# A change to a kernel

A Trainium2 kernel in raw Bass. Each change is traced through the code before it is run; then its result is given, and at the end why.

## The kernel

This version passes the check below. Parts that the changes do not touch are left out, as marked.

~~~python
from contextlib import ExitStack
import concourse.bass as bass
from concourse import mybir
F32 = mybir.dt.float32
F32R = mybir.dt.float32r
ALU = mybir.AluOpType
ACT = mybir.ActivationFunctionType
P = 128
BANK = 512
EPS = 1e-5
GATE_MIN = 0.25
LOG1P_TERMS = 9
FC2_LAG = 3
HID_RING = 4
SLOT_CHANS = 16
SLOTS = 2
def adaln_block(nc, x, log_tau, log_dt, mix, D, n1w, n1b, n2w, n2b, fc1_w, fc1_b, fc2_w, fc2_b,
                w0, w1, w2, fbias, cond, wmod, out):
    B, T, C = x.shape
    N = mix.shape[1]
    HID = fc1_w.shape[0]
    G = T // P
    KB = C // P
    MB = HID // P
    HALF = P // 2
    TILES = G * B
    NMOD = wmod.shape[1] // C
    MOD_BANKS = NMOD * C // BANK
    SA, CA, GA, SB, CB, GB, GAB2 = range(NMOD + 1)
    BANK_CHANS = BANK // TILES
    CONV_BANKS = C // BANK_CHANS
    assert N == HALF and B * C == 2 * BANK and KB == 2 and G % 4 == 0 and 2 * HALF == P
    top = slice(0, HALF)
    bot = slice(HALF, P)
    with ExitStack() as ctx:
        def tile(stack, name, shape, dt=F32, side="left"):
            return stack.enter_context(nc.sbuf_tensor(name, shape, dt, side=side))
        def sem(name):
            return ctx.enter_context(nc.semaphore(name))
# ... lines 40 to 86 left out
        conv = ExitStack()
        zh = tile(conv, "zh", [P, G, B, C])
        toep = tile(conv, "toep", [P, SLOTS, SLOT_CHANS, HALF])
        early = ExitStack()
        z = tile(early, "z", [P, 2, B, C], side="right")
# ... lines 92 to 123 left out
        ps = ctx.enter_context(nc.psum_tensor("ps", [P, 8, BANK], F32))
        acc, f1, tr, fo = (ps[:, 2 * i:2 * i + 2, :] for i in range(4))
        def by_batch(pair):
            return pair.rearrange("p a n -> p (a n)").rearrange("p (b c) -> p b c", c=C)
        mod_d = nc.dram_tensor("mod_d", (B, NMOD + 1, C), F32, kind="Internal").ap()
        toep_d = nc.dram_tensor("toep_d", (HALF, C, HALF), F32, kind="Internal").ap()
# ... lines 130 to 134 left out
        x_in = [sem("x_in0"), sem("x_in1")]
        toep_in = [sem(f"toep_in{s}") for s in range(SLOTS)]
        fc_in = [sem("fc_in0"), sem("fc_in1")]
        xr_in, stored = [sem("xr_in0"), sem("xr_in1")], sem("stored")
# ... lines 139 to 150 left out
            sem("bn_both"), sem("parts_both"), sem("mv_both"), sem("ve_both"), sem("rstd_both"), sem("nmr_both"))
        bn_done = [sem("bn_x1"), sem("bn_x2")]
        parts_done = [sem("parts_x1"), sem("parts_x2")]
        mv_done = [sem("mv_x1"), sem("mv_x2")]
        ve_done = [sem("ve_x1"), sem("ve_x2")]
        rstd_done = [sem("rstd_x1"), sem("rstd_x2")]
        nmr_done = [sem("nmr_x1"), sem("nmr_x2")]
        z_done, za_done, h_done, zh_done = sem("z_done"), sem("za_done"), sem("h_done"), sem("zh_done")
        z_mm, st_done, carried, y_mul, y_mm, y_added = sem("z_mm"), sem("st_done"), sem("carried"), sem("y_mul"), sem("y_mm"), sem("y_added")
        conv_mm, conv_added, p_added = sem("conv_mm"), sem("conv_added"), sem("p_added")
        wt_tr, wt_hi, wt_lo = sem("wt_tr"), sem("wt_hi"), sem("wt_lo")
        zn_done, zn_tr, gT_done, g_split = sem("zn_done"), sem("zn_tr"), sem("gT_done"), sem("g_split")
        fc1_mm, gelu_done, hid_split, fc2_mm = sem("fc1_mm"), sem("gelu_done"), sem("hid_split"), sem("fc2_mm")
        g_hi_done, hid_hi_done, f_hi_done = sem("g_hi_done"), sem("hid_hi_done"), sem("f_hi_done")
        s1_done, s2_done, xg_done, x2_done = sem("s1_done"), sem("s2_done"), sem("xg_done"), sem("x2_done")
        zf_done, zf_tr, fT_done, f_split, f_mm = sem("zf_done"), sem("zf_tr"), sem("fT_done"), sem("f_split"), sem("f_mm")
        fb_done, tanh_done, gated, out_done = sem("fb_done"), sem("tanh_done"), sem("gated"), sem("out_done")
        def live(k):
            return not isinstance(k, int) or 0 <= k < G
        def after(k):
            return not isinstance(k, int) or k >= 0
        def sweep(eng, step, first, last, full_from, full_to):
            for t in range(first, full_from):
                step(t, t % 2)
            with eng.Fori(full_from // 2, (full_to + 1) // 2) as pair:
                for par in range(2):
                    step(pair * 2 + par, par)
            for t in range(full_to + 1, last + 1):
                step(t, t % 2)
        def kinds(t):
            return slice(0 if live(t + 2) else 1, 2 if live(t) else 1)
        FIRST_STEPS = dict(first=-2, last=G + 1, full_from=2, full_to=G - 3)
        FIRST_STEPS_LEFT = dict(FIRST_STEPS, first=2)
        STEPS = dict(first=-1, last=G + 1, full_from=2, full_to=G - 3)
        def group(t, k):
            return t[:, k, :, :] if isinstance(k, int) else t[:, bass.ds(k, 1), :, :].rearrange("p o b c -> p (o b) c")
        def dram_group(t, k):
            return t[k, :, :, :] if isinstance(k, int) else t[bass.ds(k, 1), :, :, :].rearrange("o p b c -> (o p) b c")
        def conv_chans(n):
            return slice(n * BANK_CHANS, (n + 1) * BANK_CHANS)
        def over_batches(t):
            return t.unsqueeze(1).to_broadcast([P, B, C])
        def column(v):
            return v.rearrange("(k p) -> p k", p=P)
        def spread(v, parts):
            return v.unsqueeze(0).to_broadcast([parts, v.shape[0]])
        POOL_TABLES = 14
        N_SP = LOG1P_TERMS + 9
        FC1_BANKS = KB * HID // BANK
        WEIGHT_BANKS = FC1_BANKS + MB * C // BANK
        assert 2 * WEIGHT_BANKS <= CONV_BANKS
        def weight_bank_at(n):
            return n // 2 if n % 2 and n // 2 < WEIGHT_BANKS else None
        block = ctx.enter_context(nc.Block())
        def weight_banks(fc1, fc2):
            banks = [fc1[:, k, q * BANK:(q + 1) * BANK] for k in range(KB) for q in range(HID // BANK)]
            return banks + [fc2[:, 2 * q:2 * q + 2, :].rearrange("p m c -> p (m c)") for q in range(MB // 2)]
        @block.sync
        def _(sp):
            def load_x(k, par):
                if not isinstance(k, int):
                    sp.wait_ge(x_in[par], (k - par) * 8)
                elif k >= 2:
                    sp.wait_ge(x_in[par], k // 2 * 16)
                sp.dma_start(group(h, k), dram_group(x_g, k)).then_inc(x_in[par], 16)
            with nc.allow_non_contiguous_dma(reason="columns of a few hundred words, once"):
                w = wmod.rearrange("(k p) n -> p k n", p=P)
                sp.dma_start(wm[:, :, 0:BANK], w[:, :, 0:BANK]).then_inc(wmod_a_in, 16)
                for dup in range(2):
                    sp.dma_start(mixn[:, :, dup, :], mix.rearrange("(k p) n -> p k n", p=P)).then_inc(mix_in, 16)
                sp.dma_start(wm[:, :, BANK:NMOD * C], w[:, :, BANK:NMOD * C]).then_inc(wmod_in, 16)
                load_x(0, 0)
                load_x(1, 1)
                sp.dma_start(n1w_t[:, :], spread(n1w, P)).then_inc(norm1_in, 16)
                sp.dma_start(n1b_t[:, :], spread(n1b, P)).then_inc(norm1_in, 16)
                sp.dma_start(dcol[:, 0, :], column(D)).then_inc(norm1_in, 16)
                sp.dma_start(dcol[:, 1, :], column(n1w)).then_inc(norm1_in, 16)
                sp.dma_start(drow[HALF:HALF + 1, :], spread(D, 1)).then_inc(norm1_in, 16)
            for i, w in enumerate((w0, w1, w2)):
                sp.dma_start(wn[:, i, :, :], w.rearrange("(k p) n -> p k n", p=P)).then_inc(ffn_in, 16)
            load_x(2, 0)
            load_x(3, 1)
            def columns():
                sp.dma_start(b2r[:, :], spread(fc2_b, B)).then_inc(b2_in, 16)
                sp.dma_start(fb_t[:, :], spread(fbias, P)).then_inc(columns_in, 16)
                with nc.allow_non_contiguous_dma(reason="columns of a few hundred words, once"):
                    sp.dma_start(n2w_c[:, :], column(n2w)).then_inc(columns_in, 16)
                    sp.dma_start(n2b_c[:, :], column(n2b)).then_inc(columns_in, 16)
                    sp.dma_start(fc1b_c[:, :], column(fc1_b)).then_inc(columns_in, 16)
            def rows(q, t, s):
                src = bass.AP(tensor=mod_d.tensor, offset=q * C, ap=[[0, P], [(NMOD + 1) * C, B], [1, C]])
                sp.dma_start(t[:, :, :], src).then_inc(s, 16)
            sp.wait_ge(mod_a_rows, 1)
# ... lines 244 to 260 left out
            def store_toep(k):
                row = kpad[:, k, :]
                src = bass.AP(tensor=row.tensor, offset=row.offset + HALF - 1, ap=[row.ap[0], [-1, HALF], [1, HALF]])
                sp.dma_start(toep_d[:, k * P:(k + 1) * P, :].rearrange("s c t -> c s t"), src).then_inc(k_out, 16)
# ... lines 265 to 273 left out
            def load_toep(slot):
                ring = slot % SLOTS
                for half in range(2):
                    src = toep_d[:, slot * SLOT_CHANS:(slot + 1) * SLOT_CHANS, :]
                    sp.dma_start(toep[half * HALF:(half + 1) * HALF, ring, :, :], src).then_inc(toep_in[ring], 16)
            sp.wait_ge(k_out, 16 * KB)
            sp.wait_ge(wf_split, 1)
            sp.wait_ge(p_done, G // B)
            for slot in range(SLOTS):
                load_toep(slot)
            sp.wait_ge(y_added, G)
            def load_weights(q):
                if q >= 2:
                    sp.wait_ge(wt_tr, q - 1)
                if q < FC1_BANKS:
                    k, m = q // (MB // 4), q % (MB // 4) * 4
                    src = fc1_w.rearrange("(m p) c -> p m c", p=P)[:, m:m + 4, k * P:(k + 1) * P]
                    dst = w_raw[:, q % 2, :].rearrange("p (m c) -> p m c", m=4)
                else:
                    m = (q - FC1_BANKS) * 2
                    src = fc2_w.rearrange("(k p) n -> p k n", p=P)[:, :, m * P:(m + 2) * P]
                    dst = w_raw[:, q % 2, :].rearrange("p (k n) -> p k n", k=KB)
                sp.dma_start(dst, src).then_inc(fc_in[q % 2], 16)
            for q in range(2):
                load_weights(q)
            for n in range(CONV_BANKS):
                slot = (n + 1) * BANK_CHANS // SLOT_CHANS - 1 + SLOTS
                if (n + 1) * BANK_CHANS % SLOT_CHANS == 0 and slot < C // SLOT_CHANS:
                    sp.wait_ge(conv_mm, n + 1)
                    load_toep(slot)
                q = weight_bank_at(n)
                if q is not None and q + 2 < WEIGHT_BANKS:
                    load_weights(q + 2)
            def step(i, par):
                if live(i - 2):
                    sp.wait_ge(out_done, i - 1)
                    sp.dma_start(dram_group(out_g, i - 2), tb[:, :, :]).then_inc(stored, 16)
                if live(i):
                    if isinstance(i, int) and i == 0:
                        sp.wait_ge(conv_added, CONV_BANKS)
                    sp.dma_start(xr[:, par, :, :], dram_group(x_g, i)).then_inc(xr_in[par], 16)
            sweep(sp, step, **STEPS)
            sp.wait_ge(stored, 16 * G)
        @block.gpsimd
        def _(pool):
            steps = [0]
            def alone(ins):
                steps[0] += 1
                ins.then_inc(tables_set, 1)
                pool.wait_ge(tables_set, steps[0])
            def count(t, pattern, base):
                alone(pool.iota(t, pattern=pattern, base=base, channel_multiplier=0, allow_small_or_imprecise_dtypes=True))
            alone(pool.memset(ones[:, :], 1.0))
            pool.affine_select(out=ident[:, :], in_=ones[:, :], compare_op=ALU.is_equal, fill=0.0, base=0,
# ... lines 328 to 331 left out
            count(times[:, 3, 0:G], [[P, G]], 0)
            count(times[top, 1, :], [[-1, P]], P - 1)
            count(times[bot, 1, 0:HALF], [[-1, HALF]], HALF - 1)
            count(times[top, 2, :], [[1, P]], 1)
            count(times[bot, 2, HALF:P], [[1, HALF]], 1)
            alone(pool.memset(decay[bot, 1, HALF:P], 0.0))
            alone(pool.memset(e_y[bot, 0:HALF], 0.0))
            alone(pool.memset(kpad[:, :, :], 0.0))
            alone(pool.memset(f_all[bot, :, :], 1.0))
            alone(pool.memset(st[top, 0, :, :], 0.0))
            alone(pool.memset(gk[:, :, :], 0.0))
            assert steps[0] == POOL_TABLES
            def step(t, par):
                first = isinstance(t, int) and t == -1
                def modulate():
                    if first:
                        pool.wait_ge(a_in, 32)
                    pool.wait_ge(z_done, t + 2)
                    pool.tensor_tensor(z[:, 1 - par, :, :], z[:, 1 - par, :, :], a_t[:, :, :], ALU.mult).then_inc(za_done, 1)
                if live(t + 1) and not first:
                    modulate()
                if live(t + 2) or live(t):
                    pool.wait_ge(ve_both, t + 3)
                    pool.tensor_tensor(rstd[:, par, kinds(t), :], ve[:, kinds(t), :], mhalf[:, kinds(t), :], ALU.pow) \
                        .then_inc(rstd_both, 1)
                if first:
                    modulate()
                if live(t + 1):
                    pool.wait_ge(za_done, t + 2)
                    pool.tensor_tensor(group(h, t + 1), z[:, 1 - par, :, :], sa_t[:, :, :], ALU.add).then_inc(h_done, 1)
            sweep(pool, step, **FIRST_STEPS)
            def rsqrt(which, n, par):
                pool.wait_ge(ve_done[which], n)
                pool.tensor_tensor(rstd[:, par, which, :], ve[:, which, :], mhalf[:, which, :], ALU.pow) \
                    .then_inc(rstd_done[which], 1)
            pool.wait_ge(p_done, G // B)
            for n in range(CONV_BANKS):
                hc = h[:, :, :, conv_chans(n)]
                pool.wait_ge(conv_added, n + 1)
                pool.tensor_tensor(hc, hc, p_tab[:, :, conv_chans(n)].unsqueeze(2).to_broadcast([P, G, B, BANK_CHANS]),
                                   ALU.add).then_inc(p_added, 1)
            pool.wait_ge(gates_in, 48)
            def main(i, par):
# ... lines 375 to 385 left out
                if live(i):
                    if isinstance(i, int):
                        pool.wait_ge(xr_in[par], (i // 2 + 1) * 16)
                    elif par == 0:
                        pool.wait_ge(xr_in[0], i * 8 + 16)
                    else:
                        pool.wait_ge(xr_in[1], i * 8 + 8)
                    pool.tensor_tensor(xr[:, par, :, :], xr[:, par, :, :], gab2_t[:, :, :], ALU.add).then_inc(xg_done, 1)
            sweep(pool, main, **STEPS)
        @block.scalar
        def _(act):
            with nc.allow_non_contiguous_dma(reason="columns of a few hundred words, once"):
                for k in range(KB):
                    act.dma_start(condT[:, k, :], cond[:, k * P:(k + 1) * P].rearrange("b p -> p b")).then_inc(cond_in, 16)
                act.dma_start(logs[top, 0:1], log_tau.unsqueeze(1)).then_inc(logs_in, 16)
                act.dma_start(logs[bot, 0:1], log_tau.unsqueeze(1)).then_inc(logs_in, 16)
                act.dma_start(logs[:, 1:2], bass.AP(tensor=log_dt.tensor, offset=0, ap=[[0, P], [1, 1]])).then_inc(logs_in, 16)
            act.wait_ge(cond_in, 16 * KB)
            act.activation(sil[:, 0, :, :], condT[:, :, :], ACT.Exp, scale=-1.0).then_inc(cond_exp, 1)
            act.wait_ge(sp_step, 1)
            act.activation(spl[:, 1, :], spl[:, 0, :], ACT.Exp, scale=-1.0).then_inc(log_exp, 1)
            act.wait_ge(sp_step, N_SP)
            act.wait_ge(tables_set, POOL_TABLES)
            act.activation(decay[:, 0, :], times[:, 0, :], ACT.Exp, scale=nega[:, 0:1])
            act.activation(decay[top, 1, :], times[top, 1, :], ACT.Exp, scale=nega[top, 0:1])
            act.activation(decay[bot, 1, 0:HALF], times[bot, 1, 0:HALF], ACT.Exp, scale=nega[bot, 0:1])
            act.activation(decay[:, 2, 0:G], times[:, 3, 0:G], ACT.Exp, scale=nega[:, 0:1])
            act.activation(e_y[top, :], times[top, 2, :], ACT.Exp, scale=nega[top, 0:1])
            act.activation(e_y[bot, HALF:P], times[bot, 2, HALF:P], ACT.Exp, scale=nega[bot, 0:1]).then_inc(decay_done, 1)
            def normed(out_of, in_of, which, par, done):
                for b in range(B):
                    last = act.activation(out_of[:, b, :], in_of[:, b, :], ACT.Identity,
                                          bias=nmr[:, par, which, b:b + 1], scale=rstd[:, par, which, b:b + 1])
                last.then_inc(done, 1)
            def z_of(k, par):
                act.wait_ge(nmr_both, k + 1)
                if after(k - 2):
                    act.wait_ge(h_done, k - 1)
                normed(z[:, par, :, :], group(h, k), 0, par, z_done)
            def half_states_of(k, par):
                act.wait_ge(z_mm, k + 1)
                if after(k - 2):
                    act.wait_ge(y_mul, k - 1)
                act.copy(st[bot, par, :, :], by_batch(acc)[bot, :, :]).then_inc(st_done, 1)
            def zh_of(k, par):
                act.wait_ge(nmr_both, k + 3)
                normed(group(zh, k), group(h, k), 1, par, zh_done)
            def step(t, par):
                if live(t + 1):
                    z_of(t + 1, 1 - par)
                if live(t - 1):
                    half_states_of(t - 1, 1 - par)
                if live(t):
                    zh_of(t, par)
            def times_table(r):
                act.wait_ge(p_mm, r + 1)
                act.copy(p_tab[:, r * B:(r + 1) * B, :], by_batch((fo, tr)[r % 2])).then_inc(p_done, 1)
            z_of(0, 0)
            act.wait_ge(ffn_tr, 1)
            act.copy(wT[:, :, :, :].rearrange("p a k c -> p a (k c)"), fo).then_inc(ffn_trd, 1)
            z_of(1, 1)
            act.wait_ge(ffn_mm, 1)
            act.copy(m12[:, :, :].rearrange("p k c -> p (k c)"), f1[:, 0, :]).then_inc(m12_done, 1)
            act.wait_ge(ffn_mm, 2)
            act.copy(wf[:, :, :].rearrange("p k c -> p (k c)"), f1[:, 1, :]).then_inc(wf_done, 1)
            act.wait_ge(mod_mm, 2)
            zh_of(0, 0)
            z_of(2, 0)
            half_states_of(0, 0)
            for r in range(G // B):
                times_table(r)
            zh_of(1, 1)
            assert KB * NMOD * C >= 2 * B * C
            act.wait_ge(k_ready, 1)
            act.wait_ge(mod_out, 16)
            act.wait_ge(wf_split, 1)
            sweep(act, step, **FIRST_STEPS_LEFT)
            act.wait_ge(y_added, G)
            for q, dst in enumerate(weight_banks(fc1_hi, fc2_hi)):
                act.wait_ge(wt_tr, q + 1)
                act.copy(dst, tr[:, q % 2, :]).then_inc(wt_hi, 1)
            act.wait_ge(conv_added, CONV_BANKS)
            def main(i, par):
                def gelu(m):
                    act.wait_ge(fc1_mm, i * MB + m + 1)
                    if m >= 2 or after(i - 1):
                        act.wait_ge(hid_split, i * MB + m - 1)
                    act.activation(gel[:, m % 2, :], f1[:, m % 2, :], ACT.Gelu, bias=fc1b_c[:, m:m + 1]).then_inc(gelu_done, 1)
                def channel_modulated(k):
                    for b in range(B):
                        last = act.activation(fT[:, k, b * P:(b + 1) * P], fo[:, k, b * P:(b + 1) * P], ACT.Identity,
                                              bias=sb_c[:, k, b:b + 1], scale=cb_c[:, k, b:b + 1])
                    last.then_inc(fT_done, 1)
                if live(i):
                    gelu(0)
                if live(i - 2):
                    act.wait_ge(fb_done, i - 1)
                    act.activation(tb[:, :, :], tb[:, :, :], ACT.Tanh).then_inc(tanh_done, 1)
                if live(i):
                    for m in range(1, 4):
                        gelu(m)
                if live(i - 1):
                    act.wait_ge(nmr_done[1], i)
                    normed(zf, xr[:, 1 - par, :, :], 1, 1 - par, zf_done)
                if live(i):
                    gelu(4)
                    gelu(5)
                if live(i + 1):
                    act.wait_ge(nmr_done[0], i + 2)
                    normed(zn, group(h, i + 1), 0, 1 - par, zn_done)
                if live(i):
                    gelu(6)
                if live(i - 1):
                    act.wait_ge(zf_tr, i)
                    if isinstance(i, int) and i == 1:
                        act.wait_ge(mod_columns_in, 16 * 2 * KB)
                    channel_modulated(0)
# ... lines 503 to 506 left out
                if live(i + 1):
                    act.wait_ge(zn_tr, i + 2)
                    if isinstance(i, int) and i == -1:
                        act.wait_ge(columns_in, 64)
                    for k in range(KB):
                        last = act.activation(gT[:, k, :], tr[:, k, :], ACT.Identity,
                                              bias=n2b_c[:, k:k + 1], scale=n2w_c[:, k:k + 1])
                    last.then_inc(gT_done, 1)
            sweep(act, main, **STEPS)
        @block.vector
        def _(v):
            v.wait_ge(cond_exp, 1)
            v.tensor_scalar(sil[:, 0, :, :], sil[:, 0, :, :], 1.0, None, ALU.add).then_inc(sil_step, 1)
            v.wait_ge(sil_step, 1)
            v.reciprocal(sil[:, 1, :, :], sil[:, 0, :, :]).then_inc(sil_step, 1)
# ... lines 522 to 524 left out
            def chain(ins):
                done[0] += 1
                ins.then_inc(sp_step, 1)
                v.wait_ge(sp_step, done[0])
# ... lines 529 to 531 left out
            v.wait_ge(log_exp, 1)
            chain(v.tensor_scalar(den, y, 2.0, None, ALU.add))
            chain(v.reciprocal(s2, den))
            chain(v.tensor_tensor(s, y, s2, ALU.mult))
            chain(v.tensor_tensor(s2, s, s, ALU.mult))
            chain(v.tensor_scalar(q, s2, 1.0 / (2 * LOG1P_TERMS + 1), None, ALU.mult))
            for j in range(LOG1P_TERMS - 1, 0, -1):
                chain(v.scalar_tensor_tensor(q, q, 1.0 / (2 * j + 1), s2, ALU.add, ALU.mult))
            chain(v.scalar_tensor_tensor(q, q, 1.0, s, ALU.add, ALU.mult))
            chain(v.tensor_scalar(pos, logs[:, :], 0.0, None, ALU.max))
            chain(v.scalar_tensor_tensor(q, q, 2.0, pos, ALU.mult, ALU.add))
            chain(v.scalar_tensor_tensor(nega[:, 0:1], q[:, 0:1], -1.0, q[:, 1:2], ALU.mult, ALU.mult))
            steps = [0]
            def mod(ins):
                steps[0] += 1
                ins.then_inc(mod_step, 1)
                v.wait_ge(mod_step, steps[0])
            def mod_bank(i, r):
                return v.tensor_copy(modr[:, 2 * i:2 * i + 2, :].rearrange("b a c -> b (a c)"), r)
            v.wait_ge(mod_mm, 1)
            mod(mod_bank(0, acc[0:B, 0, :]))
            v.tensor_scalar(modr[:, CA, :], modr[:, CA, :], 1.0, None, ALU.add).then_inc(mod_a_rows, 1)
            v.wait_ge(mod_mm, 2)
            mod_bank(1, acc[0:B, 1, :])
            mod_bank(2, f1[0:B, 0, :]).then_inc(mod_copied, 1)
            def gate_rows():
                v.wait_ge(mod_copied, 1)
                v.tensor_scalar(modr[:, CB, :], modr[:, CB, :], 1.0, None, ALU.add)
                gates = modr[:, GA:GB + 1:GB - GA, :]
                sign, size = gtmp[:, 0, :, :], gtmp[:, 1, :, :]
                v.tensor_scalar(sign, gates, 0.0, 2.0, ALU.is_ge, ALU.mult)
                mod(v.scalar_tensor_tensor(size, gates, -1.0, gates, ALU.mult, ALU.max))
                mod(v.tensor_scalar(size, size, GATE_MIN, None, ALU.max))
                mod(v.scalar_tensor_tensor(gates, sign, -1.0, size, ALU.add, ALU.mult))
                v.wait_ge(b2_in, 16)
                v.tensor_tensor(modr[:, GAB2, :], modr[:, GA, :], b2r[:, :], ALU.mult).then_inc(mod_rows, 1)
            def aggregate(which, bn_sem, parts_sem, mv_sem, ve_sem, n):
                _, m0, s0, _, m1, s1_ = (bn[:, which, :, i] for i in range(6))
                both, apart, spread_ = (mv[:, i, which, :] for i in range(3))
                v.wait_ge(bn_sem, n)
                v.tensor_tensor(both, m0, m1, ALU.add)
                v.tensor_tensor(apart, m0, m1, ALU.subtract)
                v.scalar_tensor_tensor(spread_, s0, C * EPS, s1_, ALU.add, ALU.add).then_inc(parts_sem, 1)
                v.wait_ge(parts_sem, n)
                v.scalar_tensor_tensor(apart, apart, 0.25, apart, ALU.mult, ALU.mult).then_inc(mv_sem, 1)
                v.wait_ge(mv_sem, n)
                v.scalar_tensor_tensor(ve[:, which, :], spread_, 1.0 / C, apart, ALU.mult, ALU.add).then_inc(ve_sem, 1)
            def bn_of(src, which):
                for b in range(B):
                    last = v.bn_stats(bn[:, which, b, :], src[:, b, :])
                return last
            def step(t, par):
                if live(t + 2):
                    if isinstance(t, int):
                        v.wait_ge(x_in[par], 16 * ((t + 2) // 2 + 1))
                    elif par == 0:
                        v.wait_ge(x_in[0], t * 8 + 32)
                    else:
                        v.wait_ge(x_in[1], t * 8 + 24)
                    last = bn_of(group(h, t + 2), 0)
                if live(t):
                    v.wait_ge(h_done, t + 1)
                    last = bn_of(group(h, t), 1)
                if live(t + 2) or live(t):
                    last.then_inc(bn_both, 1)
                    aggregate(kinds(t), bn_both, parts_both, mv_both, ve_both, t + 3)
                if live(t - 1):
                    v.wait_ge(z_mm, t)
                    if after(t - 2):
                        v.wait_ge(carried, t - 1)
                        v.wait_ge(y_mul, t - 1)
                    v.scalar_tensor_tensor(st[top, par, :, :], st[top, 1 - par, :, :], d_g[:, 0:1], by_batch(acc)[top, :, :],
                                           ALU.mult, ALU.add).then_inc(carried, 1)
                if live(t + 2) or live(t):
                    v.wait_ge(rstd_both, t + 3)
                    v.scalar_tensor_tensor(nmr[:, par, kinds(t), :], mv[:, 0, kinds(t), :], -0.5, rstd[:, par, kinds(t), :],
                                           ALU.mult, ALU.mult).then_inc(nmr_both, 1)
                if live(t - 1):
                    v.wait_ge(st_done, t)
                    if after(t - 3):
                        v.wait_ge(y_mm, t - 2)
                    v.tensor_tensor(ym[:, 1 - par, :, :], st[:, 1 - par, :, :], over_batches(mixw[:, :]), ALU.mult) \
                        .then_inc(y_mul, 1)
                if live(t - 2):
                    v.wait_ge(y_mm, t - 1)
                    v.tensor_tensor(group(h, t - 2), group(h, t - 2), by_batch(f1), ALU.add).then_inc(y_added, 1)
            step(-2, 0)
            step(-1, 1)
            v.wait_ge(mix_tr, 1)
            v.wait_ge(norm1_in, 80)
            mixps = f1[:, 1, 0:C]
            v.tensor_tensor(mixw[:, :], mixps, n1w_t[:, :], ALU.mult)
            v.tensor_tensor(mixb[top, :], mixps[top, :], n1b_t[top, :], ALU.mult)
            v.tensor_tensor(mixb[HALF:HALF + 1, :], drow[HALF:HALF + 1, :], n1b_t[HALF:HALF + 1, :], ALU.mult).then_inc(mix_step, 1)
            v.wait_ge(wz_tr, 1)
            v.tensor_copy(w_z[:, :], tr[:, 0, 0:P]).then_inc(wz_done, 1)
            v.wait_ge(decay_done, 1)
            v.wait_ge(ident_set, 1)
            v.tensor_copy(d_g[:, :], decay[top, 2, 1:2]).then_inc(dg_done, 1)
            v.tensor_tensor(dcol[:, 0, :], dcol[:, 0, :], dcol[:, 1, :], ALU.mult).then_inc(k_step, 1)
            v.wait_ge(k_mm, 1)
            v.tensor_copy(kpad[:, :, HALF - 1:P - 1], tr[:, 1, 0:P].rearrange("p (k d) -> p k d", k=KB)).then_inc(k_step, 1)
            v.wait_ge(k_step, 2)
            v.tensor_tensor(kpad[:, :, HALF - 1], kpad[:, :, HALF - 1], dcol[:, 0, :], ALU.add).then_inc(k_ready, 1)
            step(0, 0)
            gate_rows()
            v.tensor_tensor_scan(f_first[:, :], ones[top, :], decay[top, 0, :], 0.0, ALU.mult, ALU.add).then_inc(f_step, 1)
            v.wait_ge(f_step, 1)
            v.tensor_scalar(gk[:, 0, 0:G], decay[top, 2, 0:G], f_first[:, P - 1:P], None, ALU.mult).then_inc(f_step, 1)
            v.wait_ge(f_step, 2)
            v.tensor_tensor_scan(gk[:, 1, 1:G + 1], ones[top, 0:G], gk[:, 0, 0:G], 0.0, ALU.mult, ALU.add)
            v.tensor_tensor(f_all[top, :, :], f_first[:, :].unsqueeze(1).to_broadcast([HALF, G, P]),
                            decay[top, 2, 0:G].unsqueeze(2).to_broadcast([HALF, G, P]), ALU.mult).then_inc(f_step, 1)
            v.wait_ge(f_step, 3)
            v.tensor_tensor(f_all[top, :, :], f_all[top, :, :],
                            gk[:, 1, 0:G].unsqueeze(2).to_broadcast([HALF, G, P]), ALU.add).then_inc(f_ready, 1)
            v.wait_ge(wf_done, 1)
            v.tensor_copy(wf_hi[:, :, :], wf[:, :, :]).then_inc(f_step, 1)
            v.wait_ge(f_step, 4)
            v.tensor_tensor(wf_lo[:, :, :], wf[:, :, :], wf_hi[:, :, :].bitcast(F32), ALU.subtract).then_inc(wf_split, 1)
            step(1, 1)
            sweep(v, step, **FIRST_STEPS_LEFT)
            def statistics(src, which, n):
                bn_of(src, which).then_inc(bn_done[which], 1)
                aggregate(which, bn_done[which], parts_done[which], mv_done[which], ve_done[which], n)
            def shift(which, n, par):
                v.wait_ge(rstd_done[which], n)
                v.scalar_tensor_tensor(nmr[:, par, which, :], mv[:, 0, which, :], -0.5, rstd[:, par, which, :],
                                       ALU.mult, ALU.mult).then_inc(nmr_done[which], 1)
            def low_part(lo, whole, hi, done):
                v.tensor_tensor(lo, whole, hi.bitcast(F32), ALU.subtract).then_inc(done, 1)
            lows = weight_banks(fc1_lo, fc2_lo)
            highs = weight_banks(fc1_hi, fc2_hi)
            for n in range(CONV_BANKS):
                v.wait_ge(conv_mm, n + 1)
                hc = h[:, :, :, conv_chans(n)].rearrange("p g b c -> p (g b) c")
                bank = ps[:, n % 4, :].rearrange("p (c t) -> p t c", t=TILES)
                v.tensor_tensor(hc, hc, bank, ALU.add).then_inc(conv_added, 1)
                q = weight_bank_at(n)
                if q is not None:
                    v.wait_ge(wt_hi, q + 1)
                    low_part(lows[q], tr[:, q % 2, :], highs[q], wt_lo)
            def main(i, par):
                def split_hidden(m):
                    ring = m % HID_RING
                    v.wait_ge(gelu_done, i * MB + m + 1)
                    if m >= HID_RING or after(i - 1):
                        v.wait_ge(fc2_mm, i * MB + m + 1 - HID_RING)
                    v.tensor_copy(hid_hi[:, ring, :], gel[:, m % 2, :]).then_inc(hid_hi_done, 1)
                    v.wait_ge(hid_hi_done, i * MB + m + 1)
                    low_part(hid_lo[:, ring, :], gel[:, m % 2, :], hid_hi[:, ring, :], hid_split)
                if live(i - 1):
                    v.wait_ge(fc2_mm, i * MB)
                    if after(i - 2):
                        v.wait_ge(x2_done, i - 1)
                    v.tensor_tensor(s1[:, :, :], by_batch(acc), group(h, i - 1), ALU.add).then_inc(s1_done, 1)
                    v.wait_ge(s1_done, i)
                    v.tensor_tensor(s1[:, :, :], s1[:, :, :], ga_t[:, :, :], ALU.mult).then_inc(s2_done, 1)
                if live(i - 2):
                    v.wait_ge(f_mm, i - 1)
                    if after(i - 3):
                        v.wait_ge(stored, 16 * (i - 2))
                    v.tensor_tensor(tb[:, :, :], by_batch(fo), over_batches(fb_t[:, :]), ALU.add).then_inc(fb_done, 1)
                if live(i):
                    split_hidden(0)
                if live(i - 1):
                    v.wait_ge(x2_done, i)
                    statistics(xr[:, 1 - par, :, :], 1, i)
                if live(i):
                    split_hidden(1)
                if live(i - 2):
                    v.wait_ge(gated, i - 1)
                    v.tensor_tensor(tb[:, :, :], tb[:, :, :], xr[:, par, :, :], ALU.add).then_inc(out_done, 1)
                if live(i - 1):
                    shift(1, i, 1 - par)
                if live(i):
                    split_hidden(2)
# ... lines 709 to 722 left out
                if live(i + 1):
# ... lines 724 to 728 left out
                    low_part(g_lo[:, :, :], gT[:, :, :], g_hi[:, :, :], g_split)
            v.wait_ge(p_added, CONV_BANKS)
            v.wait_ge(columns_in, 64)
            sweep(v, main, **STEPS)
        @block.tensor
        def _(pe):
            def mm(o, lhs, rhs, start, stop):
                return pe.matmul(o, lhs, rhs, start=start, stop=stop)
            pe.wait_ge(sil_step, 3)
            for i, bank in enumerate((acc[0:B, 0, :], acc[0:B, 1, :], f1[0:B, 0, :])):
                pe.wait_ge(wmod_in if i else wmod_a_in, 16)
                for k in range(KB):
                    last = mm(bank, sil[:, 0, k, :], wm[:, k, i * BANK:(i + 1) * BANK], k == 0, k == KB - 1)
                if i != 1:
                    last.then_inc(mod_mm, 1)
# ... lines 744 to 758 left out
            for k in range(KB):
                last = mm(tr[:, 1, k * HALF:(k + 1) * HALF], mixw[top, k * P:(k + 1) * P], decay[top, 0, 0:HALF], True, True)
            last.then_inc(k_mm, 1)
            pe.wait_ge(ffn_trd, 1)
            pe.wait_ge(mod_copied, 1)
            pe.wait_ge(mix_step, 1)
            for i, rhs in ((1, wn[:, 2, :, :]), (0, m12[:, :, :])):
                if i == 0:
                    pe.wait_ge(m12_done, 1)
                for r in range(KB):
                    for k in range(KB):
                        last = mm(f1[:, 1 - i, r * C:(r + 1) * C], wT[:, i, k, r * P:(r + 1) * P], rhs[:, k, :], k == 0, k == KB - 1)
                last.then_inc(ffn_mm, 1)
            def times_table(r):
                if r >= 2:
                    pe.wait_ge(p_done, r - 1)
                for b in range(B):
                    last = mm(by_batch((fo, tr)[r % 2])[:, b, :], f_all[0:HALF + 1, r * B + b, :], mixb[0:HALF + 1, :], True, True)
                last.then_inc(p_mm, 1)
            def states_of(k):
                pe.wait_ge(zh_done, k + 1)
                if after(k - 1):
                    pe.wait_ge(st_done, k)
                    pe.wait_ge(carried, k)
                for b in range(B):
                    last = mm(by_batch(acc)[:, b, :], w_z[:, :], group(zh, k)[:, b, :], True, True)
                last.then_inc(z_mm, 1)
            def y_of(k, par):
                pe.wait_ge(y_mul, k + 1)
                if after(k - 1):
                    pe.wait_ge(y_added, k)
                for b in range(B):
                    last = mm(by_batch(f1)[:, b, :], e_y[:, :], ym[:, par, b, :], True, True)
                last.then_inc(y_mm, 1)
            def step(t, par):
                if live(t):
                    states_of(t)
                if live(t - 1):
                    y_of(t - 1, 1 - par)
            pe.wait_ge(wz_done, 1)
            states_of(0)
            pe.wait_ge(f_ready, 1)
            for r in range(G // B):
                times_table(r)
            states_of(1)
            y_of(0, 0)
            sweep(pe, step, **FIRST_STEPS_LEFT)
            def transpose_weights(q):
                pe.wait_ge(fc_in[q % 2], 16 * (q // 2 + 1))
                if q >= 2:
                    pe.wait_ge(wt_lo, q - 1)
                for j in range(4):
                    to = j if q < FC1_BANKS else j % 2 * 2 + j // 2
                    last = pe.transpose(tr[:, q % 2, to * P:(to + 1) * P], w_raw[:, q % 2, j * P:(j + 1) * P], ident[:, :])
                last.then_inc(wt_tr, 1)
            pe.wait_ge(y_added, G)
            for c in range(C):
                ring, place = c // SLOT_CHANS % SLOTS, c % SLOT_CHANS
                n = c // BANK_CHANS
                if place == 0:
                    pe.wait_ge(toep_in[ring], 32 * (c // SLOT_CHANS // SLOTS + 1))
                if c % BANK_CHANS == 0 and n >= 4:
                    pe.wait_ge(conv_added, n - 3)
                col = c % BANK_CHANS * TILES
                for half in (top, bot):
                    last = mm(ps[half, n % 4, col:col + TILES], toep[half, ring, place, :],
                              zh[half, :, :, c].rearrange("p g b -> p (g b)"), True, True)
                if c % BANK_CHANS == BANK_CHANS - 1:
                    last.then_inc(conv_mm, 1)
                    if weight_bank_at(n) is not None:
                        transpose_weights(weight_bank_at(n))
            def transposes(dst, src, ready, n, done):
                pe.wait_ge(ready, n)
                for k in range(KB):
                    for b in range(B):
                        last = pe.transpose(dst[:, k, b * P:(b + 1) * P], src[:, b, k * P:(k + 1) * P], ident[:, :])
                last.then_inc(done, 1)
            def main(i, par):
                def fc1(m):
                    if m == 0:
                        pe.wait_ge(g_split, i + 1)
                    if m >= 2 or after(i - 1):
                        pe.wait_ge(gelu_done, i * MB + m - 1)
                    terms = [(w, g, k) for k in range(KB) for w, g in ((fc1_hi, g_hi), (fc1_hi, g_lo), (fc1_lo, g_hi))]
                    for n, (w, g, k) in enumerate(terms):
                        last = mm(f1[:, m % 2, :], w[:, k, m * P:(m + 1) * P], g[:, k, :], n == 0, n == len(terms) - 1)
                    last.then_inc(fc1_mm, 1)
                def fc2(m):
                    ring = m % HID_RING
                    pe.wait_ge(hid_split, i * MB + m + 1)
                    if m == 0 and after(i - 1):
                        pe.wait_ge(s1_done, i)
                    for b in range(B):
                        for n, (w, g) in enumerate(((fc2_hi, hid_hi), (fc2_lo, hid_hi), (fc2_hi, hid_lo))):
                            last = pe.matmul(by_batch(acc)[:, b, :], g[:, ring, b * P:(b + 1) * P], w[:, m, :],
                                             start=m == 0 and n == 0 and b % 2 == 0, stop=m == MB - 1 and n == 2,
                                             skip_group_check=True)
                    last.then_inc(fc2_mm, 1)
                if live(i):
                    for m in range(6):
                        fc1(m)
                        if m >= FC2_LAG:
                            fc2(m - FC2_LAG)
                if live(i - 1):
                    if after(i - 2):
                        pe.wait_ge(fb_done, i - 1)
                    transposes(fo, zf, zf_done, i, zf_tr)
                if live(i):
                    for m in range(6, MB):
                        fc1(m)
                        fc2(m - FC2_LAG)
# ... lines 870 to 876 left out
                if live(i - 1):
                    pe.wait_ge(f_split, i)
                    for b in range(B):
                        terms = [(g, w, k) for k in range(KB) for g, w in ((f_hi, wf_hi), (f_hi, wf_lo), (f_lo, wf_hi))]
                        for n, (g, w, k) in enumerate(terms):
                            last = mm(by_batch(fo)[:, b, :], g[:, k, b * P:(b + 1) * P], w[:, k, :], n == 0, n == len(terms) - 1)
                    last.then_inc(f_mm, 1)
            pe.wait_ge(conv_added, CONV_BANKS)
            pe.wait_ge(wt_lo, WEIGHT_BANKS)
            sweep(pe, main, **STEPS)
_INS = ["L0_attn_x", "L0_attn_log_tau", "L0_attn_log_dt", "L0_attn_mix", "L0_attn_D", "L0_attn_norm1_w", "L0_attn_norm1_b",
        "L0_attn_norm2_w", "L0_attn_norm2_b", "L0_attn_fc1_w", "L0_attn_fc1_b", "L0_attn_fc2_w", "L0_attn_fc2_b",
        "L0_ffn_weight", "L0_ffn_aux_weight1", "L0_ffn_aux_weight2", "L0_ffn_bias", "L0_c", "L0_wmod"]
def kernel(**inputs):
# ... lines 891 to 896 left out
    for name in _INS:
# ... lines 898 to 901 left out
        args.append(nc.dram_tensor(f"in_{name}_dram", a.shape, _mybir.dt.from_np(a.dtype), kind="ExternalInput").ap())
    shape = inputs["L0_attn_x"].shape
    args.append(nc.dram_tensor("out_0_dram", shape, _mybir.dt.float32, kind="ExternalOutput").ap())
    adaln_block(nc, *args)
    r = _run(nc, [arrays], core_ids=[0])
    return r.results[0]["out_0_dram"]
~~~

## The check

Each version is built for the chip and then run in the instruction-level simulator with its race detector on. The run must end, and the outputs must be finite and agree with the reference within bounds. A version can fail by a data race, a semaphore race, a deadlock, NaN or inf, wrong values, a read of memory that it has not written, or a refusal by the build. The simulator fills memory that was never written with NaN and refuses most reads of bytes that still belong to an earlier tile.

## Change 1, to the kernel above

~~~diff
--- before.py
+++ after.py
@@ -188,6 +188,9 @@
             return t[k, :, :, :] if isinstance(k, int) else t[bass.ds(k, 1), :, :, :].rearrange("o p b c -> (o p) b c")
         def conv_chans(n):
             return slice(n * BANK_CHANS, (n + 1) * BANK_CHANS)
+        CONV_RING = (6, 7, 0, 1, 2, 3)
+        def conv_bank(n):
+            return ps[:, CONV_RING[n % len(CONV_RING)], :]
         def over_batches(t):
             return t.unsqueeze(1).to_broadcast([P, B, C])
         def column(v):
@@ -198,9 +201,9 @@
         N_SP = LOG1P_TERMS + 9
         FC1_BANKS = KB * HID // BANK
         WEIGHT_BANKS = FC1_BANKS + MB * C // BANK
-        assert 2 * WEIGHT_BANKS <= CONV_BANKS
+        assert 2 * WEIGHT_BANKS + 2 <= CONV_BANKS
         def weight_bank_at(n):
-            return n // 2 if n % 2 and n // 2 < WEIGHT_BANKS else None
+            return n // 2 - 1 if n % 2 and 0 < n // 2 <= WEIGHT_BANKS else None
         block = ctx.enter_context(nc.Block())
         def weight_banks(fc1, fc2):
             banks = [fc1[:, k, q * BANK:(q + 1) * BANK] for k in range(KB) for q in range(HID // BANK)]
@@ -431,10 +434,10 @@
                 act.wait_ge(nmr_both, k + 3)
                 normed(group(zh, k), group(h, k), 1, par, zh_done)
             def step(t, par):
-                if live(t + 1):
-                    z_of(t + 1, 1 - par)
                 if live(t - 1):
                     half_states_of(t - 1, 1 - par)
+                if live(t + 2):
+                    z_of(t + 2, par)
                 if live(t):
                     zh_of(t, par)
             def times_table(r):
@@ -449,11 +452,12 @@
             act.wait_ge(ffn_mm, 2)
             act.copy(wf[:, :, :].rearrange("p k c -> p (k c)"), f1[:, 1, :]).then_inc(wf_done, 1)
             act.wait_ge(mod_mm, 2)
+            z_of(2, 0)
             zh_of(0, 0)
-            z_of(2, 0)
             half_states_of(0, 0)
             for r in range(G // B):
                 times_table(r)
+            z_of(3, 1)
             zh_of(1, 1)
             assert KB * NMOD * C >= 2 * B * C
             act.wait_ge(k_ready, 1)
@@ -662,10 +666,11 @@
                 v.tensor_tensor(lo, whole, hi.bitcast(F32), ALU.subtract).then_inc(done, 1)
             lows = weight_banks(fc1_lo, fc2_lo)
             highs = weight_banks(fc1_hi, fc2_hi)
+            v.wait_ge(y_added, G)
             for n in range(CONV_BANKS):
                 v.wait_ge(conv_mm, n + 1)
                 hc = h[:, :, :, conv_chans(n)].rearrange("p g b c -> p (g b) c")
-                bank = ps[:, n % 4, :].rearrange("p (c t) -> p t c", t=TILES)
+                bank = conv_bank(n).rearrange("p (c t) -> p t c", t=TILES)
                 v.tensor_tensor(hc, hc, bank, ALU.add).then_inc(conv_added, 1)
                 q = weight_bank_at(n)
                 if q is not None:
@@ -802,7 +807,7 @@
                 times_table(r)
             states_of(1)
             y_of(0, 0)
-            sweep(pe, step, **FIRST_STEPS_LEFT)
+            sweep(pe, step, **dict(FIRST_STEPS_LEFT, last=G - 1))
             def transpose_weights(q):
                 pe.wait_ge(fc_in[q % 2], 16 * (q // 2 + 1))
                 if q >= 2:
@@ -811,22 +816,27 @@
                     to = j if q < FC1_BANKS else j % 2 * 2 + j // 2
                     last = pe.transpose(tr[:, q % 2, to * P:(to + 1) * P], w_raw[:, q % 2, j * P:(j + 1) * P], ident[:, :])
                 last.then_inc(wt_tr, 1)
-            pe.wait_ge(y_added, G)
-            for c in range(C):
-                ring, place = c // SLOT_CHANS % SLOTS, c % SLOT_CHANS
-                n = c // BANK_CHANS
-                if place == 0:
-                    pe.wait_ge(toep_in[ring], 32 * (c // SLOT_CHANS // SLOTS + 1))
-                if c % BANK_CHANS == 0 and n >= 4:
-                    pe.wait_ge(conv_added, n - 3)
-                col = c % BANK_CHANS * TILES
-                for half in (top, bot):
-                    last = mm(ps[half, n % 4, col:col + TILES], toep[half, ring, place, :],
-                              zh[half, :, :, c].rearrange("p g b -> p (g b)"), True, True)
-                if c % BANK_CHANS == BANK_CHANS - 1:
-                    last.then_inc(conv_mm, 1)
-                    if weight_bank_at(n) is not None:
-                        transpose_weights(weight_bank_at(n))
+            def convolve(n):
+                if n >= len(CONV_RING):
+                    pe.wait_ge(conv_added, n + 1 - len(CONV_RING))
+                for c in range(n * BANK_CHANS, (n + 1) * BANK_CHANS):
+                    ring, place = c // SLOT_CHANS % SLOTS, c % SLOT_CHANS
+                    if place == 0:
+                        pe.wait_ge(toep_in[ring], 32 * (c // SLOT_CHANS // SLOTS + 1))
+                    col = c % BANK_CHANS * TILES
+                    for half in (top, bot):
+                        last = mm(conv_bank(n)[half, col:col + TILES], toep[half, ring, place, :],
+                                  zh[half, :, :, c].rearrange("p g b -> p (g b)"), True, True)
+                last.then_inc(conv_mm, 1)
+            convolve(0)
+            convolve(1)
+            y_of(G - 1, (G - 1) % 2)
+            for n in range(2, CONV_BANKS):
+                if n == 4:
+                    pe.wait_ge(y_added, G)
+                convolve(n)
+                if weight_bank_at(n) is not None:
+                    transpose_weights(weight_bank_at(n))
             def transposes(dst, src, ready, n, done):
                 pe.wait_ge(ready, n)
                 for k in range(KB):
~~~

### Trace

1. The hunks, in order.
 - `CONV_RING = (6, 7, 0, 1, 2, 3)` and `conv_bank(n)`: the convolution's PSUM banks become a ring of six; before, banks 0 to 3.
 - The assert becomes `2 * WEIGHT_BANKS + 2 <= CONV_BANKS`; `weight_bank_at` shifts by two banks.
 - ACT `step`: half states come first, then `z_of(t + 2, par)` in place of `z_of(t + 1, 1 - par)`.
 - ACT prologue: `z_of(2, 0)` ahead of `zh_of(0, 0)`; `z_of(3, 1)` ahead of `zh_of(1, 1)`.
 - Vector: `v.wait_ge(y_added, G)` before the convolution loop; the bank comes from `conv_bank(n)`.
 - PE: the sweep ends at G-1.
 - PE: `convolve(0)`, `convolve(1)`, `y_of(G - 1, ...)`, then the rest; `y_added` is waited at n == 4 only.

2. Sizes. B*C = 1024 and KB = 2 give C = 256, B = 4. `range(6, MB)` and `gelu(6)` suit MB = 8, so FC1_BANKS = 4 and WEIGHT_BANKS = 8. T is not printed. G = 16 gives TILES 64, BANK_CHANS 8, CONV_BANKS 32, and the SP test `(n + 1) * BANK_CHANS % SLOT_CHANS` suits two banks per slot. Does the new assert hold? 18 <= 32 does. G = 8 would give 16 and stop the build, but the shape is not printed; G = 16 is taken below, the reading the SP test favours.

3. Weight schedule. n=1 gives `0 < 0`, None; n=3 gives q=0; n=5 gives 1; n=17 gives 7; n=19 gives 9 <= 8 false, so None. All eight are covered. SP, PE and Vector use the same function.

4. ACT coverage and parity. z_of(0), (1), (2), (3) run in the prologue; the sweep's t=2 does z_of(4, 0). The Fori covers t = 2..13, so it ends at z_of(15, 1); t = 14 has `live(16)` false. Each group occurs once, with par = k % 2. Half states: 0 in the prologue, then t-1 = 1..15.

5. Can ACT hang by asking for `nmr_both` too early? z_of(t+2) waits `nmr_both` >= t+3, the value zh_of(t) already needed in the same step. Vector step t, up to that increment, needs h_done t+1 (group t, from z_of(t), two steps back), z_mm t, carried and y_mul t-1, and rstd_both t+3. Pool step t first modulates group t+1, waiting z_done t+2, which z_of(t+1) gave in ACT step t-1. PE states_of(t-1) needs zh_done t and st_done t-1, both from ACT step t-1. Nothing there needs an instruction behind z_of(t+2).
 First trip t=2: half_states_of(1) waits z_mm 2; z_of(4) waits nmr_both 5 and h_done 3; Pool's rstd 5 needs z_done 4, given by z_of(3). It runs.
 Prologue: z_of(2) needs nmr_both 3 and h_done 1, and Vector `step(0, 0)` itself waits h_done 1. z_of(3) needs nmr_both 4 from `step(1, 1)`, whose Pool step needs z_done 3, given. The wf_split that precedes `step(1, 1)` needs wf_done, issued earlier on ACT.

6. Reuse of z, nmr and rstd. z_of(k) writes z[par] after h_done k-1, meaning Pool has added group k-2, the last use of that half. Vector step t+2 rewrites nmr[par] after h_done t+3, which follows z_of(t+2), and after z_mm t+2, which follows zh_of(t). Pool step t+2 rewrites rstd[par] after ve_both t+5; Vector by then has h_done t+3 and, from step t+1, z_mm t+1, hence zh_done t+1. Group 13 against Pool step 15: Vector step 14 took z_mm 14, so zh_of(13) is finished. Covered.

7. z_of(3, 1) now precedes the waits on k_ready, mod_out and wf_split. Could it overwrite memory those waits protect? It writes z[:, 1], which z_of(1, 1) already wrote before those waits. No new bytes.

8. PE end. Sweep t = 14, 15 gives states_of(15) and y_of(14). The dropped t=16 would have issued y_of(15, 1); the added call passes (15) % 2 = 1. t=17 did nothing on PE.

9. `convolve(0)` and `convolve(1)` before all y is added: operands. zh for every group: states_of(15) waited zh_done 16. Channels 0..15 are toep slot 0, ring 0: toep_in[0] >= 32, loaded by SP before its own y_added wait. Banks 6 and 7 are `fo`; its last earlier user is ACT's times-table copy r=2. SP waited `p_done` >= G//B = 4 before loading toep, so toep_in carries that read's completion to PE.

10. n = 2, 3 write banks 0 and 1, which are `acc`, without y_added. Are the two last reads of acc ordered? y_of(15) waits y_mul 16. Vector's y_mul 16 waited st_done 16, which closes ACT's read. Vector's own read, the carry counted as carried 16, is earlier on Vector than that multiply with no wait between. VectorE is a strict FIFO by the Trainium skill's TensorE page, and the op in front drains. Completion of an earlier op by a later op's increment is relied on in `aggregate`, where only the third op increments parts_sem. The DRAIN warning concerns a same-engine read of fresh data; here the earlier op only reads acc. The write needs a further PE round (y_of, four matmuls) after that.

11. n = 4, 5 write banks 2 and 3 (`f1`); the wait y_added 16 closes Vector's last read of f1 and its conflict with y_of(15). n = 6 returns to bank 6 with conv_added >= 1; n = 31 waits 26, which is n=25, the same ring place. Correct. Banks 4 and 5 stay with `transpose_weights`; ACT finished the r=3 table by p_done 4.

12. Vector's h update. conv_mm 1 no longer implies y_added 16; the added wait supplies it, on Vector's own increments. Vector reaches it after step 17, which needs y_mm 16; PE issues y_of(15) after two convolutions that need no Vector result from step 17 or later. No cycle. Pool's p_tab add still follows conv_added.

13. SP against PE. SP n=1: conv_mm 2, slot 2 into ring 0, last read by n=1. n=3: slot 3, then load_weights(2) waiting wt_tr 1, given by PE at n=3. PE n=4 needs slot 2: present. PE n=7 transposes q=2: fc_in[0] 32 and wt_lo 1, which Vector gives after bank 3 and ACT's wt_hi 1. ACT waits y_added 16, then wt_tr. PE n=8 needs conv_added 3. The pattern repeats to n=17 without a loop.

14. Operands. `conv_bank(n)[half, ...]` slices an access pattern, 64 partitions by TILES columns inside one 2 KiB bank, `start=True` with no accumulation across matmuls. The halves write different quadrants, and with no accumulation a cleared bit harms no partial sum.

15. Weighing. No failing schedule emerged. The riskiest access is n = 2 into acc bank 0, closed by y_of(15)'s `pe.wait_ge(y_mul, k + 1)` with Vector's `v.wait_ge(st_done, t)`. The residual risks are the unprinted shape behind the assert, and the carry's read being ordered only through Vector's queue. The forecast is a pass.

Verdict before the run: it passes the check (chance of passing: 83 in 100).

### Result

The version passed the check.

## Why change 1 passed

A near version failed with a data race:

~~~text
RaceCondition: Single-core race (core 0)
READ(h) without proper synchronization with prior op WRITE(h) which is DVE instruction #330, but this READ is only synchronized with DVE instructions through #329.
Prior Instruction I-1625 : DVE TensorTensor wait:S[y_mm]>=16 out=[dt.float32@h_set+15360:[[16384, 128], [1, 1024]]] in=[dt.float32@h_set+15360:[[16384, 128], [1, 1024]], dt.float32@ps_set+1024:[[4096, 128], [1, 1024]]] op=AluOpType.add  update:S[y_added]++1
[cut]
~~~

From that version to this one:

~~~diff
--- before.py
+++ after.py
@@ -667,4 +667,5 @@
             lows = weight_banks(fc1_lo, fc2_lo)
             highs = weight_banks(fc1_hi, fc2_hi)
+            v.wait_ge(y_added, G)
             for n in range(CONV_BANKS):
                 v.wait_ge(conv_mm, n + 1)
~~~

The easiest place to break was the first convolution add on Vector. It reads `h` in every group, while the last `y_added` instruction has only just written group 15 on the same engine. In the kernel before the change `pe.wait_ge(y_added, G)` stood before every convolution matmul, so `conv_mm` 1 already implied `y_added` 16. The change issues `convolve(0)` and `convolve(1)` before that wait, so `conv_mm` 1 no longer carries it. The new `v.wait_ge(y_added, G)` restores it.

The near version differs by that line only. Its message names the write: `wait:S[y_mm]>=16`, output at `h_set+15360`, which is group 15 (15 × 1024), updating `y_added`. The cut message does not print the reader; likely it is the n = 0 add `v.tensor_tensor(hc, hc, bank, ALU.add)`. Sync reached only #329, likely the group 14 add that gives `y_added` 15: `y_of(15)` waits for it, so it is seen through `y_mm` 16.

The rule comes from the message, which flags a read not synchronized with the prior DVE write. The Trainium skill's VectorE page agrees that a same-engine read-after-write needs more than program order. The PSUM side holds by code: banks 6 and 7 are free, `y_of(G - 1, ...)` precedes banks 0 and 1, and `n == 4` waits before banks 2 and 3.

The trace in hindsight. Step 12 decided it: `conv_mm` 1 no longer implies `y_added` 16, and the added Vector wait supplies it. Step 15 ranked bank 0 of `acc` as riskier, but the near run shows the `h` read as the place that breaks.

Step 10 is false where it says "with no wait between" the carry and the multiply: `v.wait_ge(st_done, t)` and `v.wait_ge(y_mm, t - 2)` stand between them, and the step cites the first itself.

Step 2 took G = 16 from unprinted shapes; `y_mm` >= 16 and the row of 16384 words, 16 groups of 1024, settle it. MB = 8 was inferred; the pass does not print it. Step 9 leans on partly left-out PE lines. The pass shows that the checker accepts the carry's `acc` read; the chip is not run.

To carry over. When a producer's wait is moved past its first signals, check each consumer that got an ordering through those signals, same-engine read-after-write included, and that it still has that ordering: from a wait on the original semaphore itself or on another signal that carries it, or from an explicit drain.
